# A change to a kernel

A Trainium2 kernel in Tile for eight cores. Each change is traced through the code before it is run; then its result is given, and at the end why.

## The inputs

From the reference program:

~~~python
kernel_name = 'mk_early_fusion_d1_tok_img1024_r4_38bcdd'
~~~

The reference program's inputs, by name, type and shape, before any split over the cores:

~~~text
x: bfloat16 [64, 3, 84, 84]
txt: bfloat16 [64, 77, 256]
L0_tok_W: bfloat16 [768, 256]
L0_attn_Wq: bfloat16 [256, 256]
L0_attn_Wk: bfloat16 [256, 256]
L0_attn_Wv: bfloat16 [256, 256]
L0_attn_gq: bfloat16 [16]
L0_attn_gk: bfloat16 [16]
L0_attn_Wo: bfloat16 [256, 256]
L0_attn_bo: bfloat16 [256]
L0_attn_ln_w: bfloat16 [256]
L0_attn_ln_b: bfloat16 [256]
L0_ffn_Wg: bfloat16 [256, 8]
L0_ffn_W1: bfloat16 [8, 256, 1024]
L0_ffn_b1: bfloat16 [8, 1024]
L0_ffn_W2: bfloat16 [8, 1024, 256]
L0_ffn_b2: bfloat16 [8, 256]
~~~

## The kernel

This version passes the check below. Parts that the changes do not touch are left out, as marked.

~~~python
import concourse.bass as bass
import concourse.tile as tile
from concourse import mybir
BF = mybir.dt.bfloat16
F16 = mybir.dt.float16
F32 = mybir.dt.float32
I32 = mybir.dt.int32
U32 = mybir.dt.uint32
ALU = mybir.AluOpType
ACT = mybir.ActivationFunctionType
AX = mybir.AxisListType
NB, T, NI, NT, D = 8, 102, 25, 77, 256
E, F, CAP = 8, 1024, 3264
GROUPS = [(0, 2), (2, 5), (5, 8)]
EPS = 1e-5
THRESH, SHARP = 0.29514, 15.0
SL = 128
Q = 4
def input_shard_spec():
    m = ("core_a", "core_b", "hbm")
    return {"x": (m, None, None, None), "txt": (m, None, None)}
def kernel(tc, ins, outs):
    nc = tc.nc
    V, S, G, PE, SP = nc.vector, nc.scalar, nc.gpsimd, nc.tensor, nc.sync
    x, txt, out = ins["x"], ins["txt"], outs[0]
    PSUM = bass.MemoryType.PSUM
    from contextlib import ExitStack
    es = ExitStack()
    with es:
        cp = es.enter_context(tc.tile_pool(name="const", bufs=1))
        wk = es.enter_context(tc.tile_pool(name="work", bufs=2))
        psp = es.enter_context(tc.tile_pool(name="psp", bufs=4, space=PSUM))
        BANKS = {"ps": 4, "av": 2, "yp": 1, "lg": 1}
        def ps(name, shape=(128, 512), dt=F32, tag="ps"):
            return psp.tile(list(shape), dt, name=name, tag=tag, bufs=BANKS[tag])
        def after(later, earlier):
            tc.add_manual_dep(later.ins, earlier.ins.name,
                              mybir.DependencyInfo(mybir.DependencyClass.NoSync, mybir.DependencyReason.DATA),
                              reason="accumulation groups share a bank")
        def behind(later, earlier, why):
            tc.add_manual_dep(later.ins, earlier.ins.name,
                              mybir.DependencyInfo(mybir.DependencyClass.Sync, mybir.DependencyReason.DATA), reason=why)
        ET = mybir.EngineType
        order = tc.manual_schedule(engines={ET.PE, ET.DVE, ET.Activation})
        order.__enter__()
        early = ExitStack()
        pre_p = early.enter_context(tc.tile_pool(name="early", bufs=1))
        xs = pre_p.tile([96, 5, 4, 84], BF, name="xs")
        xq = x[:, :, 0:80, :].rearrange("b c (pi j r) w -> j (b c) pi (r w)", pi=5, j=4)
        for j in range(4):
            (SP if j % 2 == 0 else S).dma_start(out=xs[24 * j:24 * j + 24].rearrange("p pi r w -> p pi (r w)"), in_=xq[j])
        Ht = pre_p.tile([NT, NB, D], BF, name="Ht")
        SP.dma_start(out=Ht[:], in_=txt[:, :, :].rearrange("b t d -> t b d"))
        wraw = {}
        for n in ("Wq", "Wk", "Wv", "Wo"):
            wraw[n] = cp.tile([128, 2, D], BF, name="r" + n)
        sv = cp.tile([128, 128], BF, name="sv")
        V.memset(sv[:], 0.0)
        SP.dma_start(out=sv[0:2, :], in_=ins["L0_attn_ln_w"][:].rearrange("(k p) -> k p", p=128))
        SP.dma_start(out=sv[2:4, :], in_=ins["L0_attn_ln_b"][:].rearrange("(k p) -> k p", p=128))
        ones = cp.tile([128, 128], BF, name="ones")
        G.memset(ones[:], 1.0)
        half = cp.tile([128, 8], F32, name="half")
        V.memset(half[:], -0.5)
        warm = cp.tile([1, 1], F32, name="warm")
        S.activation(warm[:], half[0:1, 0:1], ACT.Gelu)
        ident = cp.tile([128, 128], BF, name="ident")
        G.affine_select(out=ident[:], in_=ones[:], pattern=[[-1, 128]], compare_op=ALU.is_equal, fill=0.0,
                        base=0, channel_multiplier=1)
        for n in ("Wq", "Wk"):
            G.dma_start(out=wraw[n][:], in_=ins["L0_attn_" + n][:, :].rearrange("(k p) d -> p k d", p=128))
        tw = pre_p.tile([128, 6, D], BF, name="tw")
        G.dma_start(out=tw[:], in_=ins["L0_tok_W"][:, :].rearrange("(k p) d -> p k d", p=128))
        H = cp.tile([128, NB, D], F32, name="H")
        bo = cp.tile([128, D], BF, name="bo")
        wg = cp.tile([128, 2, E], BF, name="wg")
        b2 = cp.tile([128, E, D], BF, name="b2")
        W1 = cp.tile([128, E, 2, F], BF, name="W1")
        W2 = cp.tile([128, E, 8, D], BF, name="W2")
        b1r = cp.tile([128, E, 2, 128], BF, name="b1r")
        xp = pre_p.tile([96, 4, 400], BF, name="xp")
        scr = nc.dram_tensor("patch_scr", [600, 256], BF)
        for r in range(4):
            (S.copy if r % 2 == 0 else V.tensor_copy)(
                xp[:, r, :].rearrange("p (pw pi pj) -> p pw pi pj", pi=5, pj=5),
                xs[:, :, r, 0:80].rearrange("p pi (pj pw) -> p pw pi pj", pj=5))
        xst = SP.dma_start(out=scr[:, :].rearrange("r i -> (r i)").rearrange("(q j e) -> j q e", j=4, e=1600),
                           in_=xp[:].rearrange("p r e -> p (r e)"))
        un = pre_p.tile([128, 5, 256], BF, name="un")
        und = SP.dma_start(out=un[:120, :, :], in_=scr[:, :].rearrange("(a p) i -> p a i", p=120))
        upper = cp.tile([128, 128], BF, name="upper")
        hsel = cp.tile([128, 8], BF, name="hsel")
        htmp = cp.tile([128, 8], BF, name="htmp")
        G.affine_select(out=htmp[:], in_=ones[:, :8], pattern=[[-16, 8]], compare_op=ALU.is_ge, fill=0.0,
                        base=0, channel_multiplier=1)
        G.affine_select(out=hsel[:], in_=htmp[:], pattern=[[16, 8]], compare_op=ALU.is_ge, fill=0.0,
                        base=15, channel_multiplier=-1)
        hall = pre_p.tile([32, 4, 128], BF, name="hall")
        hall2 = pre_p.tile([32, 4, 128], BF, name="hall2")
        on4 = ones[:32, :].unsqueeze(1).broadcast_to([32, 4, 128])
        G.affine_select(out=hall[:], in_=on4, pattern=[[128, 4], [1, 128]], compare_op=ALU.is_ge, fill=0.0,
                        base=0, channel_multiplier=-16)
        G.affine_select(out=hall2[:], in_=hall[:], pattern=[[-128, 4], [-1, 128]], compare_op=ALU.is_ge, fill=0.0,
                        base=15, channel_multiplier=16)
        pk = pre_p.tile([32, 2, 16], F32, name="pk")
        G.affine_select(out=pk[:], in_=ones[:32, :32].rearrange("p (j k) -> p j k", j=2), pattern=[[-1, 2], [-2, 16]],
                        compare_op=ALU.is_equal, fill=0.0, base=0, channel_multiplier=1)
        gv2 = cp.tile([2, 128], BF, name="gv2")
        G.dma_start(out=gv2[0:1, :], in_=ins["L0_attn_gq"][:].unsqueeze(0).unsqueeze(0).broadcast_to([1, 8, 16]))
        G.dma_start(out=gv2[1:2, :], in_=ins["L0_attn_gk"][:].unsqueeze(0).unsqueeze(0).broadcast_to([1, 8, 16]))
        cb = cp.tile([128, 1], F32, name="cb")
        G.memset(cb[:], -0.5 * SHARP * THRESH)
        G.affine_select(out=upper[:], in_=ones[:], pattern=[[1, 128]], compare_op=ALU.is_gt, fill=0.0,
                        base=0, channel_multiplier=-1)
        iof = cp.tile([128, 128], F32, name="iof")
        G.iota(iof[:], pattern=[[1, 128]], base=0, channel_multiplier=0, allow_small_or_imprecise_dtypes=True)
        ioe = cp.tile([128, E], F32, name="ioe")
        G.iota(ioe[:], pattern=[[SL, E]], base=0, channel_multiplier=0, allow_small_or_imprecise_dtypes=True)
        io16 = cp.tile([128, 128], F16, name="io16")
        G.tensor_scalar(io16[:], iof[:], -1000.0, 1.0, op0=ALU.add, op1=ALU.mult)
        onf = pre_p.tile([128, T], F32, name="onf")
        G.memset(onf[:], 1.0)
        shf = pre_p.tile([128, T], F32, name="shf")
        G.affine_select(out=shf[:], in_=onf[:], pattern=[[-1, T]], compare_op=ALU.is_equal, fill=0.0,
                        base=NI, channel_multiplier=1)
        shi = pre_p.tile([128, 4, NI], F32, name="shi")
        G.affine_select(out=shi[:], in_=onf[:, :NI].unsqueeze(1).broadcast_to([128, 4, NI]), pattern=[[-32, 4], [-1, NI]],
                        compare_op=ALU.is_equal, fill=0.0, base=0, channel_multiplier=1)
        trif = cp.tile([128, 8, 8], F32, name="trif")
        G.affine_select(out=trif[:], in_=onf[:, :64].rearrange("p (a b) -> p a b", a=8), pattern=[[1, 8], [-1, 8]],
                        compare_op=ALU.is_gt, fill=0.0, base=0, channel_multiplier=0)
        bsel = cp.tile([128, 4, SL], BF, name="bsel")
        G.affine_select(out=bsel[:], in_=ones[:].unsqueeze(1).broadcast_to([128, 4, SL]), pattern=[[-1, 4], [0, SL]],
                        compare_op=ALU.is_equal, fill=0.0, base=0, channel_multiplier=1)
        row0 = cp.tile([128, 128], BF, name="row0")
        G.affine_select(out=row0[:], in_=ones[:], pattern=[[0, 128]], compare_op=ALU.is_equal, fill=0.0,
                        base=0, channel_multiplier=1)
        RW = 3 * T + 128
        ress = [cp.tile([128, RW], F16, name=f"res{j}") for j in range(8)]
        for t_ in ress:
            G.memset(t_[:, 4 * T:], 0.0)
        hl = G.dma_start(out=H[NI:T, :, :], in_=txt[:, :, :].rearrange("b t d -> t b d"))
        rest = [hl] + [SP.dma_start(out=wraw[n][:], in_=ins["L0_attn_" + n][:, :].rearrange("(k p) d -> p k d", p=128))
                       for n in ("Wv", "Wo")] + [
                SP.dma_start(out=bo[:], in_=ins["L0_attn_bo"][:].unsqueeze(0).broadcast_to([128, D])),
# ... lines 146 to 152 left out
        def lnln(mv, rows, nb, tag, res, eng=V):
            ab = wk.tile([128, 2, nb], F32, name="ab", tag=tag + "ab")
# ... lines 155 to 159 left out
            y = wk.tile([128, 2 * nb], F32, name="rs_y", tag=tag + "y")
# ... lines 161 to 163 left out
            else:
                t = wk.tile([128, 2 * nb], F32, name="rs_t", tag=tag + "t")
                ti = wk.tile([128, 2 * nb], I32, name="rs_i", tag=tag + "i")
# ... lines 167 to 177 left out
            sc = wk.tile([128, nb], F32, name="sc", tag=tag + "sc")
# ... lines 179 to 182 left out
            V.tensor_tensor(sc[r], sc[r], y[r, nb:2 * nb], op=ALU.mult)
        def drain(*gens):
            gens = list(gens)
            while gens:
                for g in list(gens):
                    if next(g, "end") == "end":
                        gens.remove(g)
        x1T = cp.tile([128, 2, NB, T], BF, name="x1T")
        qp = cp.tile([128, 2, 2, NB, T], BF, name="qp")
        kk = cp.tile([128, 2, NB, T], BF, name="kk")
        def qkproj(cs, cols, nb, half, t0, w, rawt, sqt, sq):
            for c in cs:
                i, m = c // 2, c % 2
                pt = ps("qk")
                for k in range(2):
                    PE.matmul(pt[:, :cols], lhsT=wqk[:, k, i, 128 * m:128 * m + 128], rhs=x1T[:, k, half:half + nb, t0:t0 + w],
                              start=k == 0, stop=k == 1)
                S.activation(rawt[:, c, :], pt[:, :cols], ACT.Identity, bias=bqk[:, c:c + 1])
                sq.tensor_tensor(sqt[:, c, :], rawt[:, c, :], rawt[:, c, :], op=ALU.mult)
                yield
        def invnorm(ss, rows, n, tag, res):
            y = pre_p.tile([128, n], F32, name="in_y", tag=tag + "y")
            t = pre_p.tile([128, n], F32, name="in_t", tag=tag + "t")
            ti = pre_p.tile([128, n], I32, name="in_i", tag=tag + "i")
            rn = pre_p.tile([128, n], BF, name="rn", tag=tag + "rn")
            r = slice(0, rows)
            res.append(rn)
            V.tensor_scalar(ti[r], ss.bitcast(I32), 1, None, op0=ALU.logical_shift_right)
            yield
            V.tensor_scalar(y[r].bitcast(I32), ti[r], -1, 0x5F1FFFF9, op0=ALU.mult, op1=ALU.add)
            yield
            V.tensor_tensor(t[r], y[r], ss, op=ALU.mult)
            yield
            V.tensor_tensor(t[r], t[r], y[r], op=ALU.mult)
            yield
            V.scalar_tensor_tensor(t[r], t[r], -2.38924456, y[r], op0=ALU.add, op1=ALU.mult)
            yield
            V.tensor_scalar(rn[r], t[r], -0.703952253, 1e12, op0=ALU.mult, op1=ALU.min)
        stt_ = wk.tile([128, NB, 6], F32, name="stt_", tag="stt_")
        mvt = wk.tile([128, NB, 2], F32, name="mvt", tag="mvt")
        sct_ = cp.tile([128, NB], F32, name="sct_")
        rawt = [pre_p.tile([128, 4, Q * NT], BF, name=f"raw{q}") for q in range(2)]
        sqt = [pre_p.tile([128, 4, Q * NT], BF, name=f"sq{q}") for q in range(2)]
        x1p, rnt, lt = {}, [[], []], [[], []]
        def text_stats(q):
            for b in range(Q * q, Q * q + Q):
                V.bn_stats(stt_[:NT, b, :], Ht[:, b, :])
                yield
            for b in range(Q * q, Q * q + Q):
                V.bn_aggr(mvt[:NT, b, :], stt_[:NT, b, :])
                yield
        def text_ln(q, eng):
            return lnln(mvt[:, Q * q:Q * q + Q, :], NT, Q, f"lt{q}", lt[q], eng)
        def text_x1(q):
            V.tensor_copy(sct_[:NT, Q * q:Q * q + Q], lt[q][1][:NT, :])
            x1p[q] = ps("x1p", (128, 2, Q, 128), BF)
            for bb in range(Q):
                b = Q * q + bb
                x1 = wk.tile([128, D], BF, name="x1", tag="x1", bufs=4)
                V.tensor_scalar(x1[:NT], Ht[:, b, :], mvt[:NT, b, 0:1], lt[q][0][:NT, Q + bb:Q + bb + 1], op0=ALU.subtract, op1=ALU.mult)
                for m in range(2):
                    PE.transpose(x1p[q][:, m, bb, :NT], x1[:NT, 128 * m:128 * m + 128], ident[:NT, :NT])
        def text_x1T(q):
            for m in range(2):
                S.copy(x1T[:, m, Q * q:Q * q + Q, NI:T], x1p[q][:, m, :, :NT])
        def text_qk(q, cs, sq):
            return qkproj(cs, Q * NT, Q, Q * q, NI, NT, rawt[q], sqt[q], sq)
        def text_ss(q):
            sst = ps("sst", tag="lg" if q == 0 else "yp")
            for bb in range(Q):
                for c in range(4):
                    o0 = 32 * bb + 8 * c
                    PE.matmul(sst[:NT, o0:o0 + 8], lhsT=sqt[q][:, c, NT * bb:NT * bb + NT], rhs=hsel[:], start=True, stop=True)
            return invnorm(sst[:NT, :128], NT, 128, f"it{q}", rnt[q])
        def text_rnT(q):
            tp = ps("rnp", (128, Q, 256), BF)[:32]
            for bb in range(Q):
                PE.transpose(tp[:, bb, :NT], rnt[q][0][:NT, 32 * bb:32 * bb + 32], ident[:NT, :NT])
            rnT = wk.tile([32, Q, NT], BF, name="rnT", tag="rnT")
            S.copy(rnT[:], tp[:, :, :NT])
            return rnT
        def text_norm(q, rnT, vs):
            for v in vs:
                c = v // 2 if v < 4 else v - 2
                rb = ps("rb")
                PE.matmul(rb[:, :Q * NT], lhsT=hrow[:, v, :], rhs=rnT[:].rearrange("h b t -> h (b t)"), start=True, stop=True)
                o = (qp[:, v // 2, v % 2, :, :] if v < 4 else kk[:, v - 4, :, :])[:, Q * q:Q * q + Q, NI:T]
                if v >= 4:
                    rs_ = wk.tile([128, Q * NT], BF, name="rs_", tag="rs_")
                    S.copy(rs_[:], rb[:, :Q * NT])
                    rb = rs_
                (V if v < 4 else G).tensor_tensor(o, rb[:, :Q * NT].rearrange("p (b t) -> p b t", b=Q),
                                rawt[q][:, c, :].rearrange("p (b t) -> p b t", b=Q), op=ALU.mult)
                yield
        def smalls():
            par = pre_p.tile([32, 2], F32, name="par")
            V.reduce_sum(par[:], pk[:], axis=AX.X)
            yield
            for v in range(6):
                if v < 4:
                    V.tensor_scalar(hrow[:, v, :], hall2[:, v // 2, :], par[:, v % 2:v % 2 + 1], None, op0=ALU.mult)
                else:
                    V.tensor_copy(hrow[:, v, :], hall2[:, v - 2, :])
                yield
            gps = ps("gps", (128, 1024), BF, tag="yp")
            PE.transpose(gps[:, :2], gv2[:, :], ident[:2, :2])
            gT = cp.tile([128, 2], F32, name="gT")
            V.tensor_copy(gT[:], gps[:, :2])
            yield
            for i in range(2):
                for m in range(2):
                    V.tensor_scalar(gsel[:, i, m, 16 * i + 8 * m:16 * i + 8 * m + 8], hsel[:], gT[:, i:i + 1], None, op0=ALU.mult)
                    yield
        hrow = cp.tile([32, 6, 128], BF, name="hrow")
        gsel = cp.tile([128, 2, 2, 32], BF, name="gsel")
        V.memset(gsel[:], 0.0)
        unT = pre_p.tile([128, 2, NB, 96], BF, name="unT")
        V.memset(unT[:, :, :, 75:96], 0.0)
        vps = ps("vps", (128, 1024), BF)
        PE.transpose(vps[:, :4], sv[:4, :], ident[:4, :4])
        vT = cp.tile([128, 4], F32, name="vT")
        S.copy(vT[:], vps[:, :4])
        lnb = cp.tile([128, 2], BF, name="lnb")
        S.copy(lnb[:], vps[:, 2:4])
        wqk = cp.tile([128, 2, 2, D], BF, name="wqk")
        for i, n in enumerate(("Wq", "Wk")):
            for k in range(2):
                S.activation(wqk[:, k, i, :], wraw[n][:, k, :], ACT.Copy, scale=vT[:, k:k + 1])
        bps = ps("bps")
        for i, n in enumerate(("Wq", "Wk")):
            for m in range(2):
                for k in range(2):
                    mi = PE.matmul(bps[:, 2 * i + m:2 * i + m + 1], lhsT=wraw[n][:, k, 128 * m:128 * m + 128],
                                   rhs=lnb[:, k:k + 1], start=k == 0, stop=k == 1)
                    if i + m > 0 and k == 0:
                        after(mi, last)
                    last = mi
        bqk = cp.tile([128, 4], F32, name="bqk")
        S.copy(bqk[:], bps[:, :4])
        sm = smalls()
        drain(text_stats(0))
        drain(text_ln(0, V))
        text_x1(0)
        text_x1T(0)
        drain(text_stats(1))
        ln1 = text_ln(1, G)
        for _ in range(3):
            next(ln1)
        for _ in text_qk(0, range(4), V):
            next(sm)
            next(sm)
        for hf in range(2):
            tp = ps("ups", (128, 1024), BF)
            for a in range(5):
                PE.transpose(tp[:, 120 * a:120 * a + 120], un[:120, a, 128 * hf:128 * hf + 128], ident[:120, :120])
            (V.tensor_copy if hf == 0 else S.copy)(unT[:, hf, :, :75], tp[:, :600].rearrange("p (b u) -> p b u", b=NB))
        in0 = text_ss(0)
        sti = wk.tile([128, 2, 6], F32, name="sti", tag="sti")
        mvi = wk.tile([128, 2, 2], F32, name="mvi", tag="mvi")
        emb = [ps("emb", tag="av") for q in range(2)]
        for q in range(2):
            n = 0
            for j in range(3):
                for hf in range(2):
                    for bb in range(Q):
                        PE.matmul(emb[q][32 * bb:32 * bb + 32, :D], lhsT=unT[:, hf, Q * q + bb, j:96:3], rhs=tw[:, 2 * j + hf, :],
                                  start=n == 0, stop=n == 5)
                    n += 1
        drain(ln1)
        text_x1(1)
        for q in range(2):
            V.bn_stats(sti[:, q, :], emb[q][:, :D])
            V.bn_aggr(mvi[:, q, :], sti[:, q, :])
        li = []
        lni = lnln(mvi, 128, 2, "li", li, G)
        for _ in range(3):
            next(lni)
        text_x1T(1)
        drain(in0)
        rnT0 = text_rnT(0)
        ri, sci = li
        nmi = wk.tile([128, 1], F32, name="nmi", tag="nmi")
        V.scalar_tensor_tensor(nmi[:], mvi[:, 1, 0:1], -1.0, ri[:, 3:4], op0=ALU.mult, op1=ALU.mult)
        for q in range(2):
            x1 = wk.tile([128, D], BF, name="x1i", tag="x1i")
            if q == 0:
                V.tensor_scalar(x1[:], emb[q][:, :D], mvi[:, q, 0:1], ri[:, 2 + q:3 + q], op0=ALU.subtract, op1=ALU.mult)
            else:
                S.activation(x1[:], emb[q][:, :D], ACT.Identity, bias=nmi[:, 0:1], scale=ri[:, 3:4])
            tp = ps("x1ip", (128, 1024), BF, tag="lg" if q == 0 else "yp")
            for m in range(2):
                PE.transpose(tp[:, 128 * m:128 * m + 128], x1[:, 128 * m:128 * m + 128], ident[:])
            (V.tensor_copy if q == 0 else S.copy)(
                x1T[:, :, Q * q:Q * q + Q, 0:NI], tp[:, :256].rearrange("p (m b t) -> p m b t", m=2, b=Q)[:, :, :, :NI])
        drain(text_norm(0, rnT0, (0, 1)), sm)
        rawi = pre_p.tile([128, 4, NB * NI], BF, name="rawi")
        sqi = pre_p.tile([128, 4, NB * NI], BF, name="sqi")
        drain(qkproj(range(4), NB * NI, NB, 0, 0, NI, rawi, sqi, V))
        drain(lni)
        ssi = ps("ssi", tag="lg")
        for q in range(2):
            for c in range(4):
                PE.matmul(ssi[:100, 32 * q + 8 * c:32 * q + 8 * c + 8], lhsT=sqi[:, c, 100 * q:100 * q + 100], rhs=hsel[:],
                          start=True, stop=True)
        rni = []
        drain(invnorm(ssi[:100, :64], 100, 64, "ii", rni))
        rni = rni[0]
        drain(text_norm(0, rnT0, (4, 2, 5, 3)))
        def H_img(bs):
            for b in bs:
                S.copy(H[0:NI, b, :], emb[b // Q][32 * (b % Q):32 * (b % Q) + NI, :D])
        H_img(range(2))
        tp = ps("rnpi", (128, 1024), BF, tag="yp")
        for q in range(2):
            PE.transpose(tp[:32, 100 * q:100 * q + 100], rni[:100, 32 * q:32 * q + 32], ident[:100, :100])
        rnTi = wk.tile([32, 200], BF, name="rnTi", tag="rnTi")
        S.copy(rnTi[:], tp[:32, :200])
        for v in (0, 1, 4, 2, 3, 5):
            c = v // 2 if v < 4 else v - 2
            rb = ps("rbi")
            PE.matmul(rb[:, :NB * NI], lhsT=hrow[:, v, :], rhs=rnTi[:], start=True, stop=True)
            o = (qp[:, v // 2, v % 2, :, :] if v < 4 else kk[:, v - 4, :, :])[:, :, 0:NI]
            V.tensor_tensor(o, rb[:, :NB * NI].rearrange("p (b t) -> p b t", b=NB),
                            rawi[:, c, :].rearrange("p (b t) -> p b t", b=NB), op=ALU.mult)
        sc2 = cp.tile([128, NB, 2], F32, name="sc2")
        G.memset(sc2[:, :, 0], 1.0)
        def v_scale(q):
            sps = ps("sps", tag="yp")
            PE.matmul(sps[:T, 0:Q], lhsT=shf[:NT, :], rhs=sct_[:NT, Q * q:Q * q + Q], start=True, stop=False, skip_group_check=True)
            for bb in range(Q):
                PE.matmul(sps[:NI, bb:bb + 1], lhsT=shi[:, bb, :], rhs=sci[:, q:q + 1],
                          start=False, stop=bb == Q - 1, skip_group_check=True)
            V.tensor_copy(sc2[:T, Q * q:Q * q + Q, 1], sps[:T, :Q])
        v_scale(0)
        H_img(range(2, 8))
        for b_ in (b2, b1r):
            G.memset(b_[:], 0.0)
        SP.dma_start(out=b2[0:1], in_=ins["L0_ffn_b2"][:, :].unsqueeze(0))
        SP.dma_start(out=b1r[0:4], in_=ins["L0_ffn_b1"][:, :].rearrange("e (a f p) -> f e a p", a=2, p=128))
        def text1():
            drain(text_qk(1, (0, 1), G))
            yield
            drain(text_qk(1, (2, 3), G))
            yield
            drain(text_ss(1))
            yield
            rnT = text_rnT(1)
            yield
            drain(text_norm(1, rnT, (4, 0, 1)))
            yield
            drain(text_norm(1, rnT, (5, 2, 3)))
            v_scale(1)
            for b in range(NB):
                G.tensor_tensor(H[:T, b, :], H[:T, b, :], bo[:T, :], op=ALU.add)
        GR = [{"gi": gi, "b0": b0, "nb": b1 - b0} for gi, (b0, b1) in enumerate(GROUPS)]
        state = {}
        cnt = cp.tile([128, 17], F32, name="cnt")
        V.memset(cnt[:], 0.0)
        top = cp.tile([1, 8], F32, name="top")
        V.memset(top[:], 0.0)
        mv2 = cp.tile([128, NB, 2], F32, name="mv2")
        def stage2(b):
            gt = wk.tile([128, 2, 16], F32, name="gt", tag="gt", bufs=3)
            gv = wk.tile([128, D], BF, name="gv", tag="gv", bufs=3)
            vp = ps("vp")
            for k in range(2):
                last = PE.matmul(vp[:T, :D], lhsT=x1T[:, k, b, :], rhs=wraw["Wv"][:, k, :], start=k == 0, stop=k == 1)
            n = 0
            for v in range(6):
                i, m = (0, v // 2) if v < 4 else (1, v - 4)
                mi = PE.matmul(vp[:T, 256:288], lhsT=qp[:, m, v % 2, b, :] if i == 0 else kk[:, m, b, :], rhs=gsel[:, i, m, :],
                               start=v == 0, stop=v == 5)
                if v == 0:
                    after(mi, last)
            V.tensor_tensor(gt[:T], vp[:T, 256:288].rearrange("p (a h) -> p a h", a=2),
                            sc2[:T, b, :].unsqueeze(2).broadcast_to([T, 2, 16]), op=ALU.mult)
            V.tensor_tensor(gv[:T].rearrange("p (h d) -> p h d", d=16), vp[:T, :D].rearrange("p (h d) -> p h d", d=16),
                            gt[:T, 1, :].unsqueeze(2).broadcast_to([T, 16, 16]), op=ALU.mult)
            yield
            for j in range(4):
                sp = ps("sp")
                for m in range(2):
                    PE.matmul(sp[:T, 2 * T * m:2 * T * m + 2 * T], lhsT=kk[32 * j:32 * j + 32, m, b, :],
                              rhs=qp[32 * j:32 * j + 32, m, :, b, :], start=True, stop=True)
                res = ress[4 * (b % 2) + j]
                S.activation(res[:T, :4 * T], sp[:T, :4 * T], ACT.Tanh, bias=cb[:T, 0:1], scale=0.5 * SHARP)
                if j % 2 == 1:
                    yield
            av = ps("av", tag="av")
            PE.matmul(av[:, :D], lhsT=ones[:T, :], rhs=gv[:T, :], start=True, stop=False, skip_group_check=True)
            for j in range(4):
                res = ress[4 * (b % 2) + j]
                for s4 in range(4):
                    h = 8 * (s4 // 2) + 2 * j + s4 % 2
                    mi = PE.matmul(av[:, 16 * h:16 * h + 16], lhsT=res[:T, T * s4:T * s4 + 128], rhs=gv[:T, 16 * h:16 * h + 16],
                                   start=False, stop=(j == 3 and s4 == 3), skip_group_check=True)
            coll = wk.tile([128, D], BF, name="coll", tag="coll")
            V.tensor_tensor(coll[:T].rearrange("p (h d) -> p h d", d=16), av[:T, :D].rearrange("p (h d) -> p h d", d=16),
                            gt[:T, 0, :].unsqueeze(2).broadcast_to([T, 16, 16]), op=ALU.mult)
            yield
            tp = ps("cp", (128, 1024), BF)
            for m in range(2):
                PE.transpose(tp[:, 128 * m:128 * m + T], coll[:T, 128 * m:128 * m + 128], ident[:T, :T])
            cT = wk.tile([128, 2, T], BF, name="cT", tag="cT")
            V.tensor_copy(cT[:], tp[:, :256].rearrange("p (m t) -> p m t", m=2)[:, :, :T])
            yield
            for k in range(2):
                PE.matmul(av[:T, 256:512], lhsT=cT[:, k, :], rhs=wraw["Wo"][:, k, :], start=k == 0, stop=k == 1)
            V.tensor_tensor(H[:T, b, :], H[:T, b, :], av[:T, 256:512], op=ALU.add)
            st2 = wk.tile([128, 6], F32, name="st2", tag="st2")
            V.bn_stats(st2[:T, :], H[:T, b, :])
            V.bn_aggr(mv2[:T, b, :], st2[:T, :])
        acc = cp.tile([128, 24], BF, name="acc")
        V.memset(acc[:], 0.0)
        for gd in GR:
            gd["x2"] = cp.tile([128, gd["nb"], D], BF, name=f"x2_{gd['gi']}")
            G.memset(gd["x2"][96:128], 0.0)
            gd["pm"] = cp.tile([128, gd["nb"], 8], F32, name=f"pm_{gd['gi']}")
            G.memset(gd["pm"][96:128], 0.0)
            gd["n"] = cp.tile([1, 12], I32, name=f"n32_{gd['gi']}")
            for j, c_ in enumerate((1, SL, 4, 2)):
                G.memset(gd["n"][:, 8 + j:9 + j], c_)
        def onehot(gd, ep):
            for e in (2 * ep, 2 * ep + 1):
                for i in range(gd["nb"]):
                    V.tensor_scalar(gd["S"][:, i, e, :], io16[:, :SL], gd["pm"][:, i, e:e + 1], None, op0=ALU.is_equal)
        def stage3(gd):
            gi, b0, nb, x2, pm, n32 = (gd[n] for n in ("gi", "b0", "nb", "x2", "pm", "n"))
            a2 = wk.tile([128, nb], F32, name="a2", tag="a2")
            V.tensor_scalar(a2[:T], mv2[:T, b0:b0 + nb, 1], EPS, None, op0=ALU.add)
            r2 = wk.tile([128, nb], F32, name="r2", tag="r2")
            G.tensor_tensor(r2[:T], a2[:T], half[:T, :nb], op=ALU.pow)
            yield
            nm = wk.tile([128, nb], F32, name="nm", tag="nm")
            V.scalar_tensor_tensor(nm[:T], mv2[:T, b0:b0 + nb, 0], -1.0, r2[:T], op0=ALU.mult, op1=ALU.mult)
            lgp = ps("lgp", tag="lg")
            x2T = wk.tile([128, nb, 2, T], BF, name="x2T", tag="x2T", bufs=1)
            for i in range(nb):
                if i % 2 == 0:
                    S.activation(x2[:T, i, :], H[:T, b0 + i, :], ACT.Identity, bias=nm[:T, i:i + 1], scale=r2[:T, i:i + 1])
                else:
                    V.tensor_scalar(x2[:T, i, :], H[:T, b0 + i, :], mv2[:T, b0 + i, 0:1], r2[:T, i:i + 1],
                                    op0=ALU.subtract, op1=ALU.mult)
            yield
            tp = ps("x2p", (128, nb, 2, 128), BF)
            for i in range(nb):
                for m in range(2):
                    PE.transpose(tp[:, i, m, :T], x2[:T, i, 128 * m:128 * m + 128], ident[:T, :T])
            V.tensor_copy(x2T[:], tp[:, :, :, :T])
            yield
            last = None
# ... lines 534 to 539 left out
            lg = wk.tile([128, nb, 8], F32, name="lg", tag="lg")
            S.copy(lg[:T].rearrange("p b e -> p (b e)"), lgp[:T, :8 * nb])
            mx = wk.tile([128, nb, 8], F32, name="mx", tag="mx")
            ix = wk.tile([128, nb, 8], U32, name="ix", tag="ix")
            for i in range(nb):
                V.max(mx[:T, i, :], lgp[:T, 8 * i:8 * i + 8])
            for i in range(nb):
                V.max_index(ix[:T, i, :], mx[:T, i, :], lg[:T, i, :])
            mk = cp.tile([128, nb, 24], BF, name=f"mk_{gi}")
            gd["mk"] = mk
# ... lines 550 to 554 left out
            pp = lgp[:T, 32:32 + 24 * nb].rearrange("p (b e) -> p b e", e=24)
            mi = PE.matmul(pp, lhsT=upper[:T, :T], rhs=mk[:T], start=True, stop=False, skip_group_check=True)
            after(mi, last)
            for sh in range(1, nb):
                PE.matmul(pp[:, sh:nb, :], lhsT=ones[:T, :T], rhs=mk[:T, 0:nb - sh, :], start=False, stop=False, skip_group_check=True)
            last = PE.matmul(pp, lhsT=ones[:T, :T], rhs=acc[:T, :].unsqueeze(1).broadcast_to([T, nb, 24]),
                             start=False, stop=True, skip_group_check=True)
            for i in range(nb):
                mi = PE.matmul(lgp[0:1, 128:136], lhsT=ones[:T, 0:1], rhs=mk[:T, i, 16:24], start=i == 0, stop=i == nb - 1)
# ... lines 564 to 568 left out
            Sm = late.tile([128, nb, E, SL], BF, name="S_", tag="S_")
            gd["S"] = Sm
            for ep in range(1 if gi < len(GROUPS) - 1 else 4):
                onehot(gd, ep)
            lp = cp.tile([128, nb, 24], F32, name=f"lp_{gi}")
# ... lines 574 to 578 left out
            if gi < len(GROUPS) - 1:
                row = wk.tile([128, nb, 8], F32, name="row", tag="row")
                V.tensor_tensor(row[:T], lp[:T, :, 16:24], ioe[:T].unsqueeze(1).broadcast_to([T, nb, 8]), op=ALU.add)
                idf = wk.tile([128, 2, nb], F32, name="idf", tag="idf")
                rw = wk.tile([128, nb, 8], F32, name="rw", tag="rw")
# ... lines 584 to 586 left out
                idx = cp.tile([128, 2, nb], U32, name=f"idx_{gi}")
                gd["idx"] = idx
                V.tensor_scalar(idx[:T], idf[:T], float(E * SL - 1), None, op0=ALU.min)
            d = wk.tile([128, nb, 8], F32, name="d", tag="d")
            V.tensor_tensor(d[:T], mx[:T, :, 0:1].broadcast_to([T, nb, 8]), lg[:T], op=ALU.subtract)
            th = wk.tile([128, nb, 8], F32, name="th", tag="th")
            S.activation(th[:T], d[:T], ACT.Tanh, scale=0.5)
            nu = wk.tile([128, nb, 8], F32, name="nu", tag="nu")
# ... lines 595 to 598 left out
            z = wk.tile([128, nb], F32, name="z", tag="z")
            V.reduce_sum(z[:T], nu[:T], axis=AX.X)
            V.tensor_tensor(nu[:T], nu[:T], mk[:T, :, 8:16], op=ALU.mult)
            w12 = cp.tile([128, 2, nb], F32, name=f"w12_{gi}")
# ... lines 603 to 608 left out
        def exchange():
            thr = cp.tile([128, 16], F32, name="thr")
            state["thr"] = thr
            cps = ps("cps", tag="lg")
            PE.matmul(cps[:, :16], lhsT=ones[:T, :], rhs=acc[:T, 0:16], start=True, stop=True)
            V.tensor_copy(cnt[:, :16], cps[:, :16])
            V.reduce_max(cnt[0:1, 16:17], top[:], axis=AX.X)
            call = cp.tile([128, 8, 17], F32, name="call")
# ... lines 617 to 621 left out
            pre = cp.tile([128, 8, 16], F32, name="pre")
            big = cp.tile([1, 2], F32, name="big")
            V.reduce_max(big[:, 0:1], call[0:1, :, 16], axis=AX.X)
            flag = cp.tile([1, 1], I32, name="flag")
# ... lines 626 to 629 left out
            off = cp.tile([128, 8], F32, name="off")
# ... lines 631 to 634 left out
        def experts(gd):
            gi, nb, x2, Sm = gd["gi"], gd["nb"], gd["x2"], gd["S"]
            gd["ydr"] = nc.dram_tensor(f"y_rows{gi}", [E * SL, D], BF)
            xes, hs, ys = {}, {}, {}
            shp = {}
            for eng, et in ((PE, ET.PE), (S, ET.Activation), (V, ET.DVE)):
# ... lines 641 to 644 left out
                rg = [eng.shape_register(8 * (gi % 2) + e) for e in range(E)]
                rows2 = (one, one) if et == ET.PE else (wide, four) if et == ET.Activation else (wide, two)
                for e in range(E):
                    shp[et, e] = rg[e]
# ... lines 649 to 656 left out
            def dispatch(ep):
# ... lines 658 to 669 left out
                xe = late.tile([128, 2, 2, SL], BF, name="xe", tag="xe")
# ... lines 671 to 674 left out
            def layer1(e):
# ... lines 676 to 678 left out
                for a in range(2):
                    hp = ps("hp", (128, 4, SL))
                    PE.matmul(hp[:].shape_from_register(shp["PE4", e]), lhsT=b1r[:, e, a, :],
                              rhs=bsel[:].shape_from_register(shp["PE4", e]), start=True, stop=False, skip_group_check=True)
                    for f in range(4):
                        for m in range(2):
                            PE.matmul(hp[:, f, :].shape_from_register(shp[ET.PE, e]),
                                      lhsT=W1[:, e, m, 128 * (4 * a + f):128 * (4 * a + f) + 128],
                                      rhs=xes[e // 2][:, e % 2, m, :].shape_from_register(shp[ET.PE, e]),
                                      start=False, stop=(f == 3 and m == 1), skip_group_check=True)
                    r = shp[ET.Activation, e]
                    S.activation(hT[:, 4 * a:4 * a + 4, :].shape_from_register(r), hp[:].shape_from_register(r), ACT.Gelu)
            def layer2(e):
                ep, e2 = e // 2, e % 2
                if e2 == 0:
                    ys[ep] = ps("yp", (128, 2, D), tag="yp")
                yp = ys[ep]
                mi = PE.matmul(yp[:, e2, :], lhsT=row0[:], rhs=b2[:, e, :], start=True, stop=False)
                if "ylast" in state:
                    after(mi, state["ylast"])
                for f in range(8):
                    mi = PE.matmul(yp[:, e2, :], lhsT=hs[e][:, f, :], rhs=W2[:, e, f, :], start=False, stop=f == 7)
                state["ylast"] = mi
                if e2 == 1:
                    y = late.tile([128, 2, D], BF, name="y", tag="y" if gi < len(GROUPS) - 1 else f"yl{ep}", bufs=2 if gi < len(GROUPS) - 1 else 1)
                    if gi < len(GROUPS) - 1:
                        S.copy(y[:], yp[:])
                    else:
                        for h in range(2):
                            S.activation(y[:, h, :], yp[:, h, :], ACT.Copy, scale=gd["ws"][:, 2 * ep + h:2 * ep + h + 1])
                    gd.setdefault("y", []).append(y)
                    if gi < len(GROUPS) - 1:
# ... lines 711 to 722 left out
        def weights(gd):
            gi, b0, nb = gd["gi"], gd["b0"], gd["nb"]
            mk, lp, w12, thr = gd["mk"], gd["lp"], gd["w12"], state["thr"]
            kf = cp.tile([128, nb, 16], F32, name=f"kf{gi}")
# ... lines 727 to 732 left out
            wt = cp.tile([128, nb, 2], F32, name=f"wt{gi}")
            gd["wt"] = wt
            V.reduce_sum(wt[:T], kf[:T].rearrange("p b (k e) -> p b k e", k=2), axis=AX.X)
            if gi == len(GROUPS) - 1:
                wf = cp.tile([128, nb, 8], BF, name="wf")
                V.tensor_tensor(wf[:T], kf[:T, :, 0:8], kf[:T, :, 8:16], op=ALU.add)
                wsp = ps("wsp", tag="lg")
                last = None
                for e in range(E):
# ... lines 742 to 746 left out
                ws = cp.tile([128, E], F32, name="ws")
                V.tensor_copy(ws[:], wsp[:, :E])
                gd["ws"] = ws
        def store(gd, i, fin, pool=None):
            b0 = gd["b0"]
            ev = (pool or evp).tile([128, 8, D], BF, name="ev", tag="ev")
            with tc.collective(replica_groups=[list(range(8))], shared_outs=[ev[:T]], sems=1) as cc:
                (rs,) = cc.sems
                cc.remote_dma_broadcast_einops(ev[:T], fin, remote_sem=rs, repeat="R p f -> S p R f")
                cc.wait_inc(rs, 16, acquire=[ev[:T]])
            ov = out[:, :, :].rearrange("(r b) t d -> t r b d", r=8)
            SP.dma_start(out=ov[0:96, :, b0 + i, :], in_=ev[0:96])
            (S if gd["gi"] == len(GROUPS) - 1 else G).dma_start(out=ov[96:T, :, b0 + i, :], in_=ev[96:T])
        def combine(gd):
            gi, b0, nb = gd["gi"], gd["b0"], gd["nb"]
            wt, idx = gd["wt"], gd["idx"]
            for i in range(nb):
                fin = late.tile([128, D], BF, name="fin", tag="fin")
                hy = late.tile([128, D], F32, name="hy", tag="hy")
                for kk_ in range(2):
                    yk = late.tile([128, D], BF, name="yk", tag=f"yk{kk_}")
                    G.indirect_dma_start(out=yk[:T, :], out_offset=None, in_=gd["ydr"][:, :],
                                         in_offset=bass.IndirectOffsetOnAxis(ap=idx[:T, kk_, i:i + 1], axis=0))
                    V.scalar_tensor_tensor(hy[:T] if kk_ == 0 else fin[:T, :], yk[:T, :], wt[:T, i, kk_:kk_ + 1],
                                           H[:T, b0 + i, :] if kk_ == 0 else hy[:T], op0=ALU.mult, op1=ALU.add)
                store(gd, i, fin[:T, :])
        def slots_T(gd):
            gd["ST"] = []
            for i in range(gd["nb"]):
                sp = ps("swp", (128, E, 128), BF)
                for e in range(E):
                    PE.transpose(sp[:, e, :T], gd["S"][:T, i, e, :], ident[:T, :T])
                ST = late.tile([128, E, T], BF, name="ST", tag=f"ST{i}", bufs=1)
                (V.tensor_copy if i % 2 == 0 else S.copy)(ST[:], sp[:, :, :T])
                gd["ST"].append(ST)
        def combine_last(gd):
            ops = [ps("op", tag="av" if i < 2 else "lg") for i in range(gd["nb"])]
            for e in range(E):
                for i in range(gd["nb"]):
                    PE.matmul(ops[i][:T, :D], lhsT=gd["ST"][i][:, e, :], rhs=gd["y"][e // 2][:, e % 2, :], start=e == 0, stop=e == E - 1)
                    if i == gd["nb"] - 1 and e < E - 1:
                        yield
            for i in range(gd["nb"]):
                fin = late.tile([128, D], BF, name="fin", tag="fin")
                V.tensor_tensor(fin[:T, :], ops[i][:T, :D], H[:T, gd["b0"] + i, :], op=ALU.add)
                store(gd, i, fin[:T, :])
        def dense(dp_):
            for gd in GR:
                nb, b0 = gd["nb"], gd["b0"]
                n = nb * T
                wd = dp_.tile([128, 3, E], F32, name="wd", tag="wd")
                V.tensor_tensor(wd[:T, :nb], gd["kf"][:T, :, 0:8], gd["kf"][:T, :, 8:16], op=ALU.add)
                tp = ps("xdp", (128, nb, 2, 128), BF)
                for i in range(nb):
                    for m in range(2):
                        PE.transpose(tp[:, i, m, :T], gd["x2"][:T, i, 128 * m:128 * m + 128], ident[:T, :T])
                xd = dp_.tile([128, 2, 3, T], BF, name="xd", tag="xd")
                V.tensor_copy(xd[:, :, :nb, :].rearrange("p m b t -> p b m t"), tp[:, :, :, :T])
                ac = dp_.tile([128, 3, D], F32, name="ac", tag="ac")
                V.tensor_copy(ac[:T, :nb], H[:T, b0:b0 + nb, :])
                for e in range(E):
                    hd = dp_.tile([128, 8, 3 * T], BF, name="hd", tag="hd")
                    for f in range(8):
                        hp = ps("hd_")
                        PE.matmul(hp[:, :n], lhsT=b1r[:, e, f // 4, :], rhs=bsel[:, f % 4, 0:1].broadcast_to([128, n]), start=True, stop=False)
                        for m in range(2):
                            PE.matmul(hp[:, :n], lhsT=W1[:, e, m, 128 * f:128 * f + 128],
                                      rhs=xd[:, m, :nb, :].rearrange("p b t -> p (b t)"), start=False, stop=m == 1)
                        S.activation(hd[:, f, :n], hp[:, :n], ACT.Gelu)
                    for i in range(nb):
                        yp = ps("yd", tag="av")
                        PE.matmul(yp[:T, :D], lhsT=row0[:, :T], rhs=b2[:, e, :], start=True, stop=False)
                        for f in range(8):
                            PE.matmul(yp[:T, :D], lhsT=hd[:, f, T * i:T * i + T], rhs=W2[:, e, f, :], start=False, stop=f == 7)
                        V.scalar_tensor_tensor(ac[:T, i, :], yp[:T, :D], wd[:T, i, e:e + 1], ac[:T, i, :], op0=ALU.mult, op1=ALU.add)
                for i in range(nb):
                    fin = dp_.tile([128, D], BF, name="find", tag="fin")
                    V.tensor_copy(fin[:T], ac[:T, i, :])
                    store(gd, i, fin[:T, :], dp_)
        def step(g, n=1):
            for _ in range(n):
                if next(g, "end") == "end":
                    return False
            return True
        att = [stage2(b) for b in range(NB)]
        rt_ = [stage3(gd) for gd in GR]
# ... lines 833 to 835 left out
        def fill(r, part):
            for w in plan.get(r, ("", ""))[part].split():
                step(t1 if w == "t" else (rt_ if w[0] == "r" else ex)[int(w[1])])
        t1 = text1()
        for r in range(-1, NB + 2):
# ... lines 841 to 851 left out
            if r == 3:
                early.close()
                fast = es.enter_context(ExitStack())
                late = fast.enter_context(tc.tile_pool(name="late", bufs=2, reuse_waits="tile"))
                evp = fast.enter_context(tc.tile_pool(name="evp", bufs=3, reuse_waits="tile"))
                hTs = [late.tile([128, 8, SL], BF, name=f"hT{j}", bufs=1) for j in range(3)]
# ... lines 858 to 890 left out
        with tc.If(flag > 0):
            with tc.tile_pool(name="dense", bufs=2) as dp_:
                dense(dp_)
~~~

## The check

Each version is built for the chip and then run in the instruction-level simulator with its race detector on. The run must end, and the outputs must be finite and agree with the reference within bounds. A version can fail by a data race, a semaphore race, a deadlock, NaN or inf, wrong values, a read of memory that it has not written, or a refusal by the build. The simulator fills memory that was never written with NaN and refuses most reads of bytes that still belong to an earlier tile. Tile gives a tile its slot at its first write; tiles of one tag take their slots in the order in which the code first writes them, while other ready work may be reordered; a deadlock over slots is found when the kernel is built.

## Change 1, to the kernel above

~~~diff
--- before.py
+++ after.py
@@ -37,6 +37,10 @@
             tc.add_manual_dep(later.ins, earlier.ins.name,
                               mybir.DependencyInfo(mybir.DependencyClass.NoSync, mybir.DependencyReason.DATA),
                               reason="accumulation groups share a bank")
+        def spin(n, cols=512):
+            jp = ps("spin", tag="yp")
+            for _ in range(n):
+                PE.matmul(jp[:, :cols], lhsT=ident[:], rhs=wraw["Wq"][:].rearrange("p k d -> p (k d)")[:, :cols], start=True, stop=True)
         def behind(later, earlier, why):
             tc.add_manual_dep(later.ins, earlier.ins.name,
                               mybir.DependencyInfo(mybir.DependencyClass.Sync, mybir.DependencyReason.DATA), reason=why)
@@ -321,14 +325,16 @@
         S.copy(bqk[:], bps[:, :4])
         sm = smalls()
         drain(text_stats(0))
+        spin(8)
         drain(text_ln(0, V))
         text_x1(0)
         text_x1T(0)
+        spin(2)
         drain(text_stats(1))
         ln1 = text_ln(1, G)
         for _ in range(3):
             next(ln1)
-        for _ in text_qk(0, range(4), V):
+        for _ in text_qk(0, (0, 1, 2), V):
             next(sm)
             next(sm)
         for hf in range(2):
@@ -336,6 +342,9 @@
             for a in range(5):
                 PE.transpose(tp[:, 120 * a:120 * a + 120], un[:120, a, 128 * hf:128 * hf + 128], ident[:120, :120])
             (V.tensor_copy if hf == 0 else S.copy)(unT[:, hf, :, :75], tp[:, :600].rearrange("p (b u) -> p b u", b=NB))
+        for _ in text_qk(0, (3,), V):
+            next(sm)
+        spin(1)
         in0 = text_ss(0)
         sti = wk.tile([128, 2, 6], F32, name="sti", tag="sti")
         mvi = wk.tile([128, 2, 2], F32, name="mvi", tag="mvi")
@@ -358,8 +367,6 @@
         for _ in range(3):
             next(lni)
         text_x1T(1)
-        drain(in0)
-        rnT0 = text_rnT(0)
         ri, sci = li
         nmi = wk.tile([128, 1], F32, name="nmi", tag="nmi")
         V.scalar_tensor_tensor(nmi[:], mvi[:, 1, 0:1], -1.0, ri[:, 3:4], op0=ALU.mult, op1=ALU.mult)
@@ -369,12 +376,13 @@
                 V.tensor_scalar(x1[:], emb[q][:, :D], mvi[:, q, 0:1], ri[:, 2 + q:3 + q], op0=ALU.subtract, op1=ALU.mult)
             else:
                 S.activation(x1[:], emb[q][:, :D], ACT.Identity, bias=nmi[:, 0:1], scale=ri[:, 3:4])
-            tp = ps("x1ip", (128, 1024), BF, tag="lg" if q == 0 else "yp")
+            tp = ps("x1ip", (128, 1024), BF, tag="ps" if q == 0 else "yp")
             for m in range(2):
                 PE.transpose(tp[:, 128 * m:128 * m + 128], x1[:, 128 * m:128 * m + 128], ident[:])
             (V.tensor_copy if q == 0 else S.copy)(
                 x1T[:, :, Q * q:Q * q + Q, 0:NI], tp[:, :256].rearrange("p (m b t) -> p m b t", m=2, b=Q)[:, :, :, :NI])
-        drain(text_norm(0, rnT0, (0, 1)), sm)
+        drain(in0)
+        rnT0 = text_rnT(0)
         rawi = pre_p.tile([128, 4, NB * NI], BF, name="rawi")
         sqi = pre_p.tile([128, 4, NB * NI], BF, name="sqi")
         drain(qkproj(range(4), NB * NI, NB, 0, 0, NI, rawi, sqi, V))
@@ -387,7 +395,7 @@
         rni = []
         drain(invnorm(ssi[:100, :64], 100, 64, "ii", rni))
         rni = rni[0]
-        drain(text_norm(0, rnT0, (4, 2, 5, 3)))
+        drain(text_norm(0, rnT0, (4, 5, 0, 1, 2, 3)), sm)
         def H_img(bs):
             for b in bs:
                 S.copy(H[0:NI, b, :], emb[b // Q][32 * (b % Q):32 * (b % Q) + NI, :D])
~~~

### Trace

**Step 1. The hunks in order.**
- Hunk 1 adds `spin(n, cols=512)`: one PSUM tile `jp` of tag `yp` (one bank), `n` matmuls with `ident` and `wraw["Wq"]`.
- Hunk 2 adds `spin(8)` after `drain(text_stats(0))` and `spin(2)` after `text_x1T(0)`, and cuts `text_qk(0, range(4), V)` to `(0, 1, 2)`.
- Hunk 3 puts `text_qk(0, (3,), V)` with one `next(sm)` per trip, then `spin(1)`, after the `ups` transposes and before `text_ss(0)`.
- Hunk 4 removes `drain(in0)` and `rnT0 = text_rnT(0)` after `text_x1T(1)`.
- Hunk 5 moves `x1ip` for q=0 from tag `lg` to `ps`, puts the two removed lines after the image loop, and drops `drain(text_norm(0, rnT0, (0, 1)), sm)`.
- Hunk 6 makes the later call `drain(text_norm(0, rnT0, (4, 5, 0, 1, 2, 3)), sm)`.

**Step 2. Operands of `spin`.** `wraw["Wq"]` is `[128, 2, 256]` bf16, so the rearranged view is `[128, 512]` and `[:, :512]` takes it whole. `lhsT=ident[:]` is `[128, 128]` bf16. The output is 128 x 512 fp32, 2048 bytes per partition, which is the one-bank limit that the Trainium skill's PSUM page states for one matmul. The names are closures: `ident` and `wraw` are bound before the first call. Bytes: `ident` comes from `G.affine_select`, `Wq` from the `G.dma_start` over `("Wq", "Wk")`; the `bps` matmuls already read `wraw["Wq"]` on the tensor engine before `spin(8)`. Legal and written.

**Step 3. Can a tile that nobody reads hold up or collide on `yp`?** The tag has one slot. The first-write order in `yp` is now: `jp` (8 matmuls), `jp` (2), `jp` (1), `x1ip` q=1, `gps`, `rnpi`, `sps`, and so on. Each `jp` has tensor-engine accessors only, so its release depends on earlier matmuls alone. Its successor's first writer is also the tensor engine, later in the fixed order. The row-tile hazard of the PSUM page concerns two tensor writes from different row tiles into one bank. Here `spin` has K=128, and `x1ip` transposes `x1` with K=128 as well, so both use the full set of rows. Every matmul in `spin` has `start=True, stop=True`, so no accumulation group stays open. No other engine touches `jp`. Closed.

**Step 4. Does `x1ip` q=1 come clean after `spin(1)`?** The transposes fill columns 0–255 as bf16, and `S.copy` reads `tp[:, :256]` viewed as m, b, t with t=32, sliced to 25. All read columns are written by the two transposes. The copy waits on them, and `gps` waits for that copy's release. Closed.

**Step 5. Counting `sm`.** `smalls` yields once after `par`, six times for `hrow` rows, once after the `gps` copy, then four times for `gsel`: 12 yields. Before the change four trips made 8 nexts, so `gps` was included. Now trips c=0,1,2 make 6 and c=3 makes 1: 7 in all. Next 1 writes `par`; nexts 2 to 7 write `hrow[:, 0]` to `hrow[:, 5]`. Is any `hrow` row missing when `text_norm` reads it, starting at v=4? No: row 4 was written at next 6, row 5 at next 7. `gps` has not started, so it does not occupy `yp` around `spin(1)`.

**Step 6. Is the rest of `sm` finished in time?** The call `drain(text_norm(0, rnT0, (4, 5, 0, 1, 2, 3)), sm)` alternates and removes each generator only when it ends. Trip 1 runs v=4 and then the `gps` transpose and `gT` copy; trips 2 to 5 write the four `gsel` pieces; trip 6 ends `sm`. `gsel` is read by the matmuls with `rhs=gsel[:, i, m, :]` in `stage2`, which is printed here at those lines and stepped only after this drain. `V.memset(gsel[:], 0.0)` stands earlier. `rnpi`, the next `yp` tile, is written after the drain, when `gps` has been read. Closed.

**Step 7. `sqt[0]` before `text_ss(0)`.** `text_ss` reads `sqt[q][:, c, ...]` for c=0..3. Column 3 now comes from `text_qk(0, (3,), V)`, which stands before `in0 = text_ss(0)`. Its activation writes `rawt[:, 3, :]` and vector squares it; its `x1T` text part was copied by `text_x1T(0)`. All four columns exist.

**Step 8. The life of `sst` in `lg`.** `sst` is now live until the delayed `drain(in0)`, since `invnorm` reads `ss` in the shift and in `t = y*ss`. With `x1ip` q=0 still in the one-slot `lg` tag, there would be a tile wanting a slot whose holder is read later in vector order. The hunk moves it to `ps`, so the question is whether anything else enters `lg` meanwhile. The next is `ssi`, written after `drain(in0)` and the image `qkproj`. `sst` has had both reads by then in the fixed order. No cycle.

**Step 9. Are four `ps` slots enough?** Around `x1ip` q=0: the `qk` tiles end at their activations, both `ups` tiles at their copies, `x1p[1]` at `text_x1T(1)`, all printed before. Only `x1ip` q=0 is live through its `V.tensor_copy`. Then `rnp` takes a slot, ending at `S.copy(rnT[:], ...)`. In the six-trip norm each `rb` ends inside its trip: v=4,5 at `S.copy(rs_[:], ...)`, the others at the vector multiply. No tile is held by a later access than a claimant of its slot. The 1024-column bf16 tile is 2048 bytes, so it fits the bank.

**Step 10. Cross-engine order for moved `in0`.** Vector: x1 for q=0, then the copy of `x1ip` q=0, then the six `invnorm` ops, needing only `sst`. Tensor: transposes q=0, q=1, then `rnp` needing `rn`. Scalar: `text_x1T(1)` copies, activation q=1, copy q=1, then `rnT`. Each wait points to something earlier in code, so the fixed orders are acyclic. `res.append(rn)` runs at the first next, before `text_rnT(0)` indexes `rnt[0][0]`.

**Step 11. Late `text_norm` and its buffers.** `rnT` has two slots, and only `rnT0` is taken before `text1`. `rs_` has two slots: v=4 and v=5 fill them, freed by the two GpSimd multiplies, which read SBUF only. The writes go to `[:, 0:4, NI:T]` of `qp` and `kk`; image writes go to `0:NI`. `rawt[0]` is not rewritten. The skipped early (0, 1) call is covered, since all six v appear once.

**Step 12. Unseen lines.** Parts of `lnln` and `stage2` are left out; `lni` is still advanced three times before `ri, sci = li`, and drained later as before, so no count there changed.

**Step 13. Weighing.** No fault was found. The riskiest new access is the delayed read of `sst` from the one-slot `lg` bank; `tag="ps" if q == 0 else "yp"` keeps the slot free of claimants until `drain(in0)`. Next is the unread `jp`, closed by tensor-only, full-row writes. The arithmetic that reaches the output is the same, so the forecast is a pass.

Verdict before the run: it passes the check (chance of passing: 91 in 100).

### Result

The version passed the check.

## Why change 1 passed

A near version deadlocked:

~~~text
concourse.bass_interp.DeadlockException: Deadlock detected!
Tile x1ip_479 (needed by I-480, InstMatmult from kernel.py::381) is waiting for a slot of tag 'lg' of pool 'psp' (bufs=1); all of that tag's slots are held by sst_374.
If the tiles on a line above must be live at the same time, raise bufs= for their tag or give some of them another tag.
Core 0, ins I-481, InstMatmult from kernel.py::381 deadlocked waiting for instruction I-480, InstMatmult from kernel.py::381 to start in instruction I-481
Core 0, ins I-482, InstTensorCopy from kernel.py::382 deadlocked waiting for instruction I-481, InstMatmult from kernel.py::381 to complete in instruction I-482
[cut]
~~~

From that version to this one:

~~~diff
--- before.py
+++ after.py
@@ -377,5 +377,5 @@
             else:
                 S.activation(x1[:], emb[q][:, :D], ACT.Identity, bias=nmi[:, 0:1], scale=ri[:, 3:4])
-            tp = ps("x1ip", (128, 1024), BF, tag="lg" if q == 0 else "yp")
+            tp = ps("x1ip", (128, 1024), BF, tag="ps" if q == 0 else "yp")
             for m in range(2):
                 PE.transpose(tp[:, 128 * m:128 * m + 128], x1[:, 128 * m:128 * m + 128], ident[:])
~~~

The weak place is the one-slot tag `lg`, since `BANKS` gives `"lg": 1`. `sst` of `text_ss(0)` takes that slot, and its last reader is in `invnorm`, through `V.tensor_tensor(t[r], y[r], ss, op=ALU.mult)`. The change moves `drain(in0)` below the image loop, so those reads now stand after the loop on the vector engine, whose order is fixed by `tc.manual_schedule`.

In the near version `x1ip` for q=0 still asked for `lg`. The message names it: `x1ip_479` waits for a slot of `lg`, "held by sst_374". The vector copy I-482 waits for the transposes. That the `sst` reads queue behind this copy is read from the code; the lines of the message shown here do not list them.

The one differing line, `tag="ps" if q == 0 else "yp"`, takes the claimant off `lg`. The next `lg` tile is then `ssi`, first written after `drain(in0)`. Tag `ps` has four slots whose earlier tiles are all read by printed lines ahead of the loop. The original kernel kept `lg` here safely because `drain(in0)` ran before the loop.

The rule, a one-slot tile must have its last read ahead of the next claimant where, under a fixed engine order, that read would otherwise queue behind work that waits for the claimant, comes from the code and the message.

On a chip. No chip run of this version is shown, and a pass in the simulator leaves that open.

The trace in hindsight. Step 8 decided it: it names `sst` as the holder of `lg` across the moved `drain(in0)`, and the tag move as what prevents the cycle; the near version's message confirms this.

Step 10 holds: "Each wait points to something earlier in code" does not spell out the slot wait of `rnp`, but that too points back to tiles read earlier, as step 9 lists. Step 12 is false in one point: no part of `stage2` is left out, since it is printed whole; the gaps are in `lnln`, `stage3` and other places. The forecast did not turn on it. The recount of step 5 holds: 12 yields, 7 nexts before `text_ss(0)`. Step 12 names the left-out `lnln` lines; nothing rested on a guess there. The pass settles the doubts over `jp` in `yp` and over `gps` running later, in the simulator only.

To carry over. When a drain that reads a PSUM tile is moved later under a fixed engine order, list every tile of the same one-slot tag first written between the old and new place, and check that none of them precedes the drain's reads.
